# A change to a kernel

A Trainium2 kernel in Tile. Each change is traced through the code before it is run; then its result is given, and at the end why.

## The inputs

From the reference program:

~~~python
kernel_name = 'mk_prb_d1_jaxref_r8_fd708a'
_drawn_inputs = setup_inputs
def setup_inputs(seed: int=0):
    np.random.seed(seed)
    _w = jnp.asarray
    def _L0_attn_setup():
        import jax, jax.numpy as jnp
        import numpy as np
        N_HEADS = 16
        LOCAL_WINDOW = 64
        ROPE_BASE = 10000.0
        def _rotate_half(x):
            x1 = x[..., 0::2]
            x2 = x[..., 1::2]
            return jnp.stack((-x2, x1), axis=-1).reshape(x.shape)
        def _rope_cache(T, hd, dtype):
            half = hd // 2
            inv_freq = 1.0 / ROPE_BASE ** (jnp.arange(half, dtype=dtype) / half)
            t = jnp.arange(T, dtype=dtype)
            freqs = t[:, None] * inv_freq[None, :]
            cos = jnp.repeat(jnp.cos(freqs), 2, axis=-1)
            sin = jnp.repeat(jnp.sin(freqs), 2, axis=-1)
            return (cos, sin)
        key = jax.random.key(seed)
        k1, k2, k3, k4 = jax.random.split(key, 4)
        B, T, C = (2, 256, 128)
        x = jax.random.normal(k1, (B, T, C), dtype=jnp.float32)
        Wqkv = jax.random.normal(k2, (3 * C, C), dtype=jnp.float32) * 0.02
        Wproj = jax.random.normal(k3, (C, C), dtype=jnp.float32) * 0.02
        bproj = jax.random.normal(k4, (C,), dtype=jnp.float32) * 0.02
        return {'x': x, 'Wqkv': Wqkv, 'Wproj': Wproj, 'bproj': bproj}
    _L0_attn_in = _L0_attn_setup()
    def _L0_ffn_setup():
        import jax, jax.numpy as jnp
        import numpy as np
        NUM_EXPERTS = 8
        TOP_K = 2
        D = 128
        H = 4 * D
        B, S = (4, 256)
        key = jax.random.key(seed)
        ks = jax.random.split(key, 8)
        s = 0.02
        return {'x': jax.random.normal(ks[0], (B, S, D), dtype=jnp.float32), 'gate_w': jax.random.normal(ks[1], (NUM_EXPERTS, D), dtype=jnp.float32) * s, 'gate_b': jnp.zeros((NUM_EXPERTS,), dtype=jnp.float32), 'w1': jax.random.normal(ks[2], (NUM_EXPERTS, D, H), dtype=jnp.float32) * s, 'b1': jnp.zeros((NUM_EXPERTS, H), dtype=jnp.float32), 'w2': jax.random.normal(ks[3], (NUM_EXPERTS, H, D), dtype=jnp.float32) * s, 'b2': jnp.zeros((NUM_EXPERTS, D), dtype=jnp.float32)}
    _L0_ffn_in = _L0_ffn_setup()
    _d = {'L0_attn_x': _L0_attn_in['x'], 'L0_attn_Wqkv': _L0_attn_in['Wqkv'], 'L0_attn_Wproj': _L0_attn_in['Wproj'], 'L0_attn_bproj': _L0_attn_in['bproj'], 'L0_ffn_gate_w': _L0_ffn_in['gate_w'], 'L0_ffn_gate_b': _L0_ffn_in['gate_b'], 'L0_ffn_w1': _L0_ffn_in['w1'], 'L0_ffn_b1': _L0_ffn_in['b1'], 'L0_ffn_w2': _L0_ffn_in['w2'], 'L0_ffn_b2': _L0_ffn_in['b2']}
    _x0 = _d['L0_attn_x']
    _d['L0_attn_x'] = jax.random.normal(jax.random.fold_in(jax.random.key(seed), 1), (32, 256, 128), dtype=_x0.dtype)
    del _x0
    return _d
def setup_inputs(seed=0):
    import zlib
    import numpy as np
    out = dict(_drawn_inputs(seed))
    spreads = {'L0_ffn_gate_b': (0.0, 0.1), 'L0_ffn_b1': (0.0, 0.48), 'L0_ffn_b2': (0.0, 0.1)}
    factors = {'L0_attn_Wqkv': 6.39, 'L0_attn_Wproj': 6.27, 'L0_attn_bproj': 2.773}
    for name, (base, spread) in spreads.items():
        noise = np.random.default_rng([zlib.crc32(name.encode()), seed]).standard_normal(out[name].shape)
        drawn = base * np.exp(spread * noise) if base else spread * noise
        out[name] = jnp.asarray(drawn.astype(out[name].dtype))
    for name, factor in factors.items():
        out[name] = (out[name] * factor).astype(out[name].dtype)
    return out
~~~

## The kernel

This version passes the check below. Parts that the changes do not touch are left out, as marked.

~~~python
import math
from contextlib import ExitStack
import numpy as np
import concourse.bass as bass
import concourse.tile as tile
from concourse import mybir
from concourse.masks import make_identity
from concourse._compat import with_exitstack
F32 = mybir.dt.float32
I32 = mybir.dt.int32
BF16 = mybir.dt.bfloat16
AF = mybir.ActivationFunctionType
ALU = mybir.AluOpType
AX = mybir.AxisListType
PSUM = bass.MemoryType.PSUM
P = 128
NH = 16
HD = 8
WIN = 64
T = 256
NE = 8
# ... lines 22 to 24 left out
TB = 512
NT = TB // P
BT = 256
NB = 71
HB = 64
NR = HB + 12
# ... lines 31 to 39 left out
C_ALL = C_BLK + NB
def constants():
# ... lines 42 to 44 left out
    e = np.arange(NE)
    c[:, C_PRE : C_PRE + P] = p[:, None] < p[None, :]
    c[:, C_TIE : C_TIE + NE] = NE - e
    c[:, C_NUM : C_NUM + NE] = e
    c[:, C_BLK : C_BLK + NB] = np.arange(NB)
# ... lines 50 to 59 left out
        at = C_PICK + HB * i
        c[:HB, at : at + HB] = np.eye(HB, dtype=f)
        c[HB + 3 * i : HB + 3 * i + 3, at : at + HB] = 1
    half = HD // 2
    inv = f(1.0) / f(ROPE_BASE) ** (np.arange(half, dtype=f) / f(half))
    freq = np.arange(T, dtype=f)[None, :] * inv[p % 32 // 8][:, None]
    c[:, C_COS : C_COS + T] = np.cos(freq)
    c[:, C_SIN : C_SIN + T] = np.sin(freq)
    return c, np.zeros((P, 2 * P), f)
@with_exitstack
def tile_layer(
    ctx: ExitStack,
    tc: tile.TileContext,
    x: bass.AP,
    wqkv: bass.AP,
    wproj: bass.AP,
    bproj: bass.AP,
    gate_w: bass.AP,
    gate_b: bass.AP,
    w1: bass.AP,
    b1: bass.AP,
    w2: bass.AP,
    b2: bass.AP,
    cst: bass.AP,
    zero: bass.AP,
    out: bass.AP,
):
    nc = tc.nc
    B, _, D = x.shape
    H = w1.shape[2]
    NHC = H // P
    NU = B * T // TB
    NN = NU * NT
    xf = x.rearrange("b t d -> (b t) d")
    of = out.rearrange("b t d -> (b t) d")
    keep = ctx.enter_context(tc.tile_pool(name="keep", bufs=1))
    def kept(name, shape, dtype=F32):
        return keep.tile(shape, dtype, tag=name, name=name)
    ident = kept("ident", [P, P])
    make_identity(nc, ident)
    raw = ExitStack()
    rawp = raw.enter_context(tc.tile_pool(name="raw", bufs=1))
    wqkv_n = rawp.tile([P, 3, D], F32, tag="wqkv_n", name="wqkv_n")
    nc.sync.dma_start(out=wqkv_n, in_=wqkv.rearrange("(t p) c -> p t c", p=P))
    c = kept("c", [P, C_ALL])
    nc.scalar.dma_start(out=c, in_=cst)
    gw_n = rawp.tile([NE, D], F32, tag="gw_n", name="gw_n")
    nc.scalar.dma_start(out=gw_n, in_=gate_w)
    gb = kept("gb", [P, NE])
    nc.scalar.dma_start(out=gb, in_=gate_b.partition_broadcast(P))
    xs = []
    for u in range(NU):
        xu = kept(f"x{u}", [P, NT, D])
        nc.sync.dma_start(
            out=xu, in_=xf[u * TB : (u + 1) * TB, :].rearrange("(n p) d -> p n d", p=P)
        )
        xs.append(xu)
    wproj_n = rawp.tile([P, D], F32, tag="wproj_n", name="wproj_n")
    nc.scalar.dma_start(out=wproj_n, in_=wproj)
    b1_n = rawp.tile([NE * NHC, P], F32, tag="b1_n", name="b1_n")
    nc.scalar.dma_start(out=b1_n, in_=b1.rearrange("e (c p) -> (e c) p", p=P))
    bproj_b = kept("bproj_b", [P, D])
    nc.scalar.dma_start(out=bproj_b, in_=bproj.partition_broadcast(P))
    xs_d = tc.dram_tile([NB * BT, D], F32, name="xs_d")
# ... lines 124 to 132 stand in the diff
    wT = kept("wT", [P, 3, D])
    wrT = kept("wrT", [P, 2, D])
# ... lines 135 to 141 stand in the diff
    slot = kept("slot", [P, NN, 2], I32)
    exps = kept("exps", [1, NB], I32)
    b1_b = kept("b1_b", [P, NB, NHC])
    xnT = [kept(f"xnT{u}", [P, TB]) for u in range(NU)]
    with tc.tile_pool(name="ps_0", bufs=2, space=PSUM) as ps_0, raw:
        def setup(name):
            return ps_0.tile([P, 512], F32, tag="setup", name=name)
        pw = setup("pw")
        for t in range(3):
            nc.tensor.transpose(pw[:, t * D : (t + 1) * D], wqkv_n[:, t, :], ident)
        nc.vector.tensor_copy(wT[:, 2, :], pw[:, 2 * D : 3 * D])
        for t in range(2):
            natural = pw[:, t * D : (t + 1) * D].rearrange(
                "p (i s d) -> p i d s", i=4, s=4
            )
            pairs = wT[:, t, :].rearrange("p (i m two s) -> p i m two s", i=4, m=4, two=2)
            rpairs = wrT[:, t, :].rearrange("p (i m two s) -> p i m two s", i=4, m=4, two=2)
            nc.vector.tensor_copy(
                wT[:, t, :].rearrange("p (i d s) -> p i d s", i=4, d=HD), natural
# ... lines 161 to 164 left out
        nc.tensor.matmul(pw2[:, 0:NE], lhsT=gw_n, rhs=ident[0:NE, 0:NE], start=True, stop=True)
        nc.vector.tensor_copy(gwT, pw2[:, 0:NE])
        pw3 = setup("pw3")
        nc.tensor.transpose(pw3[:, 0:D], wproj_n, ident)
        nc.vector.tensor_copy(wpT, pw3[:, 0:D])
        pw4 = setup("pw4")
        n1 = NE * NHC
        nc.tensor.matmul(pw4[:, 0:n1], lhsT=b1_n, rhs=ident[0:n1, 0:n1], start=True, stop=True)
        nc.vector.tensor_copy(b1T, pw4[:, 0:n1])
    mq = kept("mq", [P, 2, 2 * HB], BF16)
    nc.vector.tensor_copy(
        mq, c[:, C_MQ : C_MQ + 4 * HB].rearrange("p (n k) -> p n k", n=2)
    )
    unit = kept("unit", [P, P], BF16)
    nc.vector.tensor_copy(unit, ident)
    unit2 = kept("unit2", [P, HB], BF16)
    nc.vector.tensor_copy(unit2[0:HB, :], ident[0:HB, 0:HB])
    nc.vector.tensor_copy(unit2[HB:P, :], ident[HB:P, HB:P])
    pick_i = kept("pick_i", [NR, 4, HB], BF16)
    nc.vector.tensor_copy(
# ... lines 185 to 229 stand in the diff
        def wide(a):
            return a.unsqueeze(2).to_broadcast([P, NN, NE])
        def col(at, n=NE):
            return c[:, at : at + n].unsqueeze(1).to_broadcast([P, NN, n])
        def highest(w, name):
            m = temp(f"m{name}", [P, NN])
            nc.vector.tensor_reduce(m, w, AX.X, ALU.max)
            oh = temp(f"oh{name}", [P, NN, NE])
            nc.vector.tensor_tensor(oh, w, wide(m), ALU.is_equal)
            yield
            nc.vector.tensor_mul(oh, oh, col(C_TIE))
            t = temp("t", [P, NN])
            nc.vector.tensor_reduce(t, oh, AX.X, ALU.max)
            yield
            nc.vector.tensor_tensor(oh, oh, wide(t), ALU.is_equal)
            return m, oh
        m0, oh0 = yield from highest(w_all, "0")
        rest = temp("rest", [P, NN, NE])
        nc.vector.scalar_tensor_tensor(rest, oh0, NEG, w_all, ALU.mult, ALU.add)
        m1, oh1 = yield from highest(rest, "1")
        ex = temp("ex", [P, NN])
        nc.vector.tensor_sub(ex, m1, m0)
        nc.scalar.activation(ex, ex, AF.Exp)
        den = temp("den", [P, NN])
        nc.vector.tensor_scalar_add(den, ex, 1.0)
        nc.vector.reciprocal(wts[:, :, 0], den)
        nc.vector.tensor_mul(wts[:, :, 1], wts[:, :, 0], ex)
        yield
        both = temp("both", [P, NN, NE])
        nc.vector.tensor_add(both, oh0, oh1)
        ones = temp("ones", [P, P])
        nc.gpsimd.memset(ones, 1.0)
        flat = both.rearrange("p n e -> p (n e)")
        pre = misc("pre")
        nc.tensor.matmul(pre, lhsT=c[:, C_PRE : C_PRE + P], rhs=flat, start=True, stop=True)
        tot = misc("tot")
        nc.tensor.matmul(tot, lhsT=ones, rhs=flat, start=True, stop=True)
        pre = pre.rearrange("p (n e) -> p n e", e=NE)
        tot = tot.rearrange("p (n e) -> p n e", e=NE)
        incl = temp("incl", [P, NN, NE])
        for e in range(NE):
            if e % 4 == 0:
                yield
            nc.vector.tensor_tensor_scan(
                incl[:, :, e], ones[:, 0:NN], tot[:, :, e], 0.0, ALU.mult, ALU.add
            )
        yield
        count = incl[:, NN - 1, :]
        nb_i = temp("nb_i", [P, NE], I32)
        nc.vector.tensor_scalar_add(nb_i, count, float(BT - 1))
        nc.vector.tensor_single_scalar(
            nb_i, nb_i, BT.bit_length() - 1, ALU.arith_shift_right
        )
        nb = temp("nb", [P, NE])
        nc.vector.tensor_copy(nb, nb_i)
        upto = temp("upto", [P, NE])
        nc.vector.tensor_tensor_scan(upto, ones[:, 0:NE], nb, 0.0, ALU.mult, ALU.add)
        first = temp("first", [P, NE])
        nc.vector.tensor_sub(first, upto, nb)
        yield
        row = temp("rest", [P, NN, NE])
        nc.vector.tensor_sub(row, incl, tot)
        nc.vector.tensor_add(row, pre, row)
        nc.vector.scalar_tensor_tensor(
            row, first.unsqueeze(1).to_broadcast([P, NN, NE]), float(BT), row, ALU.mult, ALU.add
        )
        at = temp("at", [P, NN, 2])
        for k, oh in enumerate((oh0, oh1)):
            yield
            nc.vector.tensor_mul(oh, oh, row)
            nc.vector.tensor_reduce(at[:, :, k], oh, AX.X, ALU.add)
        nc.vector.tensor_copy(slot, at)
        def blocks(a):
            return a.unsqueeze(1).to_broadcast([P, NB, NE])
        blk = c[:, C_BLK : C_BLK + NB].unsqueeze(2).to_broadcast([P, NB, NE])
        yield
        ohb = temp("ohb", [P, NB, NE])
        past = temp("past", [P, NB, NE])
        nc.vector.tensor_tensor(ohb, blk, blocks(first), ALU.is_ge)
        nc.vector.tensor_tensor(past, blk, blocks(upto), ALU.is_lt)
        nc.vector.tensor_mul(ohb, ohb, past)
        yield
        num = temp("num", [P, NB])
        nc.vector.tensor_mul(past, ohb, blocks(c[:, C_NUM : C_NUM + NE]))
        nc.vector.tensor_reduce(num, past, AX.X, ALU.add)
        nc.vector.tensor_copy(exps, num[0:1, :])
        b1e = b1T.rearrange("p (o e k) -> p o k e", o=1, e=NE)
        for k in range(NHC):
            yield
            nc.vector.tensor_mul(past, ohb, b1e[:, :, k, :].to_broadcast([P, NB, NE]))
            nc.vector.tensor_reduce(b1_b[:, :, k], past, AX.X, ALU.add)
    spread = []
    def spread_tile(n):
        for k in range(2):
            spread.append(
                nc.gpsimd.indirect_dma_start(
                    out=xs_d,
                    out_offset=bass.IndirectOffsetOnAxis(ap=slot[:, n, k : k + 1], axis=0),
                    in_=xns[n // NT][:, n % NT, :],
# ... lines 329 to 339 stand in the diff
                nc.gpsimd.memset(vst, 1.0)
                self.vsts.append(vst)
                km = fixed.tile([P, 4, HB + T], F32, tag=f"km{n}", name=f"km{n}")
                nc.gpsimd.memset(km, 0.0)
                self.kms.append(km)
                qm = fixed.tile([P, 4, T], F32, tag=f"qm{n}", name=f"qm{n}")
                nc.gpsimd.memset(qm, 0.0)
                self.qms.append(qm)
            for n in range(2):
                pair = []
                for o, kinds in enumerate(((own, nxt, own, nxt), (non, own, nxt, own))):
                    rs = fixed.tile([NR, 4, T], BF16, tag=f"rs{n}{o}", name=f"rs{n}{o}")
                    for j, kind in enumerate(kinds):
                        nc.vector.tensor_copy(
                            rs[0:HB, :, j * HB : (j + 1) * HB],
                            c[0:HB, kind].unsqueeze(1).to_broadcast([HB, 4, HB]),
                        )
                    pair.append(rs)
                self.rss.append(pair)
            self.qk = {}
            self.seqs = {}
        def misc(self, name, dtype=F32):
            return self.ps_m.tile(
                [P, 2048 // mybir.dt.size(dtype)], dtype, tag="misc", name=name
            )
        def project(self, u, t):
# ... lines 366 to 377 stand in the diff
            self.qk[u, t] = ra
        def alone(self, z, t):
            a = self.qk[z // 2, t][:, z % 2, :]
            to = (self.qms, self.kms)[t][z % 3]
            at = HB * t
            for s in range(4):
                nc.sync.dma_start(out=to[s::4, s, at : at + T], in_=a[s::4, :])
        def v(self, z):
            u, t0 = z // 2, z % 2 * T
            pv = self.misc(f"pv{z}")
            for n in range(2):
                nc.tensor.matmul(
                    pv[:, n * P : (n + 1) * P],
# ... lines 391 to 446 stand in the diff
            mx = self.seqs[z]["mx"]
            pc = self.work.tile([P, 2, 4, 4, 3], BF16, tag="pc", name=f"pc{z}")
            at = [pc[:, :, :, :, n].rearrange("p m s i -> p m i s") for n in range(3)]
            rest = self.work.tile([P, 2, 4, 4], F32, tag="rest", name=f"rest{z}")
            nc.vector.tensor_copy(at[0], mx)
            nc.vector.tensor_sub(rest, mx, at[0])
            nc.vector.tensor_copy(at[1], rest)
            nc.vector.tensor_sub(at[2], rest, at[1])
            self.seqs[z]["pc"] = pc
        def parts_rows(self, z):
            pc = self.seqs[z]["pc"]
            pm = self.misc(f"pm{z}", BF16)
            for s in range(4):
                for m in range(2):
                    nc.tensor.transpose(
# ... lines 462 to 543 stand in the diff
                    po[:, n * D : (n + 1) * D], lhsT=yT[:, n * P : (n + 1) * P], rhs=wpT,
                    start=True, stop=True,
# ... lines 546 to 595 stand in the diff
        tc.tile_pool(name="small", bufs=2) as small,
# ... lines 597 to 628 stand in the diff
    for i in done:
        tc.declare_no_dep(i, group="spread", reason="rows of their own")
    made = []
    with (
        tc.tile_pool(name="wt", bufs=3) as wt,
        tc.tile_pool(name="hid", bufs=2) as hid,
        tc.tile_pool(name="io", bufs=3) as io,
        tc.tile_pool(name="ps_h", bufs=4, space=PSUM) as ps_h,
        tc.tile_pool(name="ps_t", bufs=2, space=PSUM) as ps_t,
        tc.tile_pool(name="ps_o", bufs=2, space=PSUM) as ps_o,
        tc.manual_schedule(engines={mybir.EngineType.SP}),
    ):
        def load(b):
            e = nc.sync.value_load(exps[0:1, b : b + 1], min_val=0, max_val=NE - 1)
            x = io.tile([P, 2, D], F32, tag="xg", name=f"xg{b}")
            nc.sync.dma_start(out=x, in_=xs_d[b * BT : (b + 1) * BT, :].rearrange("(p n) d -> p n d", n=2))
            a = wt.tile([P, H], F32, tag="w1", name=f"w1_{b}")
            nc.sync.dma_start(out=a, in_=w1[bass.ds(e, 1), :, :].rearrange("o d h -> (o d) h"))
            z = wt.tile([P, NHC, D], F32, tag="w2", name=f"w2_{b}")
            nc.sync.dma_start(
                out=z, in_=w2[bass.ds(e, 1), :, :].rearrange("o (k p) d -> p (o k) d", p=P)
            )
            bias = wt.tile([P, D], F32, tag="b2", name=f"b2_{b}")
            nc.sync.dma_start(out=bias, in_=b2[bass.ds(e, 1), :].to_broadcast([P, D]))
            return x, a, z, bias
        def up(b, x, a):
            pt = ps_t.tile([P, BT], F32, tag="pt", name=f"pxg{b}")
            for n in range(2):
                nc.tensor.transpose(pt[:, n * P : (n + 1) * P], x[:, n, :], ident)
            xT = io.tile([P, BT], F32, tag="xT", name=f"xgT{b}")
            nc.vector.tensor_copy(xT, pt)
            h = hid.tile([P, NHC, BT], F32, tag="h", name=f"h{b}")
            for k in range(0, NHC, 2):
                ph = ps_h.tile([P, 2, BT], F32, tag="ph", name=f"ph{b}_{k}")
# ... lines 663 to 667 left out
                for j in range(2):
                    nc.scalar.activation(
                        h[:, k + j, :], ph[:, j, :], AF.Gelu, bias=b1_b[:, b, k + j : k + j + 1]
                    )
            return h
        def down(b, h, z, bias):
            po = ps_o.tile([P, 2, D], F32, tag="po", name=f"po{b}")
# ... lines 675 to 678 left out
                        start=(k == 0), stop=(k == NHC - 1),
                    )
            y = io.tile([P, 2, D], F32, tag="y", name=f"yg{b}")
            nc.vector.tensor_add(y, po, bias.unsqueeze(1).to_broadcast([P, 2, D]))
            made.append(
                nc.sync.dma_start(
                    out=ys_d[b * BT : (b + 1) * BT, :].rearrange("(p n) d -> p n d", n=2), in_=y
                )
            )
        last, ahead = None, [load(0), load(1)]
        for b in range(NB):
            x, a, z, bias = ahead.pop(0)
            h = up(b, x, a)
            if last is not None:
                down(*last)
            if b + 2 < NB:
# ... lines 695 to 701 stand in the diff
            for k in range(2):
                nc.gpsimd.indirect_dma_start(
# ... lines 704 to 709 stand in the diff
            nc.vector.scalar_tensor_tensor(
                r[:, j, :], y[:, j, 0, :], wts[:, n, 0:1], xs[u][:, j, :], ALU.mult, ALU.add
            )
# ... lines 713 to 736 stand in the diff
]
_OUTS = [((32, 256, 128), "float32")]
def kernel(**inputs):
    import concourse.bacc as _bacc
    import concourse.tile as _tile
    from concourse.bass_utils import run_bass_kernel_spmd as _run
    nc = _bacc.Bacc("TRN2", target_bir_lowering=False, num_devices=1)
    arrays, args = {}, []
    given = {name: np.ascontiguousarray(inputs[name]) for name in _INS}
    given["const_cols"], given["const_experts"] = constants()
    for name, a in given.items():
        arrays[f"in_{name}_dram"] = a
        args.append(
            nc.dram_tensor(
                f"in_{name}_dram", a.shape, mybir.dt.from_np(a.dtype), kind="ExternalInput"
            ).ap()
        )
    for i, (shape, dtype) in enumerate(_OUTS):
        dt = mybir.dt.from_np(np.dtype(dtype))
        args.append(nc.dram_tensor(f"out_{i}_dram", shape, dt, kind="ExternalOutput").ap())
# ... lines 757 to 760 left out
~~~

## The check

Each version is built for the chip and then run in the instruction-level simulator with its race detector on. The run must end, and the outputs must be finite and agree with the reference within bounds. A version can fail by a data race, a semaphore race, a deadlock, NaN or inf, wrong values, a read of memory that it has not written, or a refusal by the build. The simulator fills memory that was never written with NaN and refuses most reads of bytes that still belong to an earlier tile. Tile gives a tile its slot at its first write; tiles of one tag take their slots in the order in which the code first writes them, while other ready work may be reordered; a deadlock over slots is found when the kernel is built. The race detector takes semaphore waits and drains, with what follows from them, as order. Queue order serves between TensorE's matmuls and transposes, except in the row-tile case below; on another engine it does not order a compute instruction's write after an earlier compute instruction's read, whatever the distance. It also counts as data races, when nothing orders them, two engines on one PSUM bank and 32-partition quadrant, reads included; two matmuls from different row tiles of one tiling mode into one bank and quadrant; and two Pool instructions in which different Q7 cores both read or both write the same 16 partitions, the cores being counted from each operand's start partition. A wait on an engine's compute instruction covers its earlier compute instructions. Most reads of SBUF or PSUM bytes last written under another tensor's name are refused, padding included.

## Change 1, to the kernel above

~~~diff
--- before.py
+++ after.py
@@ -124,9 +124,11 @@
     ys_d = tc.dram_tile([NB * BT, D], F32, name="ys_d")
     nought = rawp.tile([P, 2 * D], F32, tag="nought", name="nought")
     nc.sync.dma_start(out=nought, in_=zero)
-    for n in range(NB):
+    for n in range(0, NB, 8):
+        m = min(8, NB - n)
         nc.sync.dma_start(
-            out=xs_d[n * BT : (n + 1) * BT, :].rearrange("(p n) d -> p (n d)", n=2), in_=nought
+            out=xs_d[n * BT : (n + m) * BT, :].rearrange("(j p n) d -> p j (n d)", j=m, n=2),
+            in_=nought.unsqueeze(1).to_broadcast([P, m, 2 * D]),
         )
     cos = c[:, C_COS : C_COS + T].unsqueeze(1).to_broadcast([P, 2, T])
     sin = c[:, C_SIN : C_SIN + T].unsqueeze(1).to_broadcast([P, 2, T])
@@ -135,7 +137,7 @@
     gwT = kept("gwT", [P, NE])
     wpT = kept("wpT", [P, D])
     b1T = kept("b1T", [P, NE * NHC])
-    nhalf = kept("nhalf", [P, 4 * NT])
+    nhalf = kept("nhalf", [P, NT])
     nc.gpsimd.memset(nhalf, -0.5)
     w_all = kept("w_all", [P, NN, NE])
     wts = kept("wts", [P, NN, 2])
@@ -185,45 +187,43 @@
         pick_i, c[0:NR, C_PICK : C_PICK + 4 * HB].rearrange("p (i k) -> p i k", i=4)
     )
     own, nxt, non = (slice(C_MK + HB * n, C_MK + HB * (n + 1)) for n in range(3))
-    def norm(us, small, misc):
-        n4 = len(us) * NT
-        st = small.tile([P, n4, 6], F32, tag="st", name=f"st{us[0]}")
-        mv = small.tile([P, n4, 2], F32, tag="mv", name=f"mv{us[0]}")
-        for n in range(n4):
-            nc.vector.bn_stats(st[:, n, :], xs[us[n // NT]][:, n % NT, :])
+    def norm(u, small, misc):
+        st = small.tile([P, NT, 6], F32, tag="st", name=f"st{u}")
+        mv = small.tile([P, NT, 2], F32, tag="mv", name=f"mv{u}")
+        for n in range(NT):
+            nc.vector.bn_stats(st[:, n, :], xs[u][:, n, :])
             nc.vector.bn_aggr(mv[:, n, :], st[:, n, :])
-        ve = small.tile([P, n4], F32, tag="ve", name=f"ve{us[0]}")
+        ve = small.tile([P, NT], F32, tag="ve", name=f"ve{u}")
         nc.vector.tensor_scalar_add(ve, mv[:, :, 1], EPS)
-        rstd = small.tile([P, n4], F32, tag="rstd", name=f"rstd{us[0]}")
-        nc.gpsimd.tensor_tensor(rstd, ve, nhalf[:, 0:n4], ALU.pow)
-        off = small.tile([P, n4], F32, tag="off", name=f"off{us[0]}")
+        rstd = small.tile([P, NT], F32, tag="rstd", name=f"rstd{u}")
+        nc.gpsimd.tensor_tensor(rstd, ve, nhalf, ALU.pow)
+        yield
+        off = small.tile([P, NT], F32, tag="off", name=f"off{u}")
         nc.vector.scalar_tensor_tensor(off, mv[:, :, 0], -1.0, rstd, ALU.mult, ALU.mult)
-        for u in us:
-            xn = xns[u]
-            for n in range(NT):
-                m = (u - us[0]) * NT + n
-                nc.scalar.activation(
-                    xn[:, n, :], xs[u][:, n, :], AF.Identity,
-                    bias=off[:, m : m + 1], scale=rstd[:, m : m + 1],
-                )
-            nc.gpsimd.tensor_add(
-                xs[u], xs[u], bproj_b.unsqueeze(1).to_broadcast([P, NT, D])
-            )
-            pt = misc(f"pt{u}")
-            for n in range(NT):
-                nc.tensor.transpose(pt[:, n * P : (n + 1) * P], xn[:, n, :], ident)
-            nc.vector.tensor_copy(xnT[u], pt)
-            pg = misc(f"pg{u}")
-            for n in range(NT):
-                nc.tensor.matmul(
-                    pg[:, n * NE : (n + 1) * NE], lhsT=xnT[u][:, n * P : (n + 1) * P],
-                    rhs=gwT, start=True, stop=True,
-                )
-            nc.vector.tensor_add(
-                w_all[:, u * NT : (u + 1) * NT, :],
-                pg[:, 0 : NT * NE].rearrange("p (n e) -> p n e", e=NE),
-                gb.unsqueeze(1).to_broadcast([P, NT, NE]),
-            )
+        xn = xns[u]
+        for n in range(NT):
+            nc.scalar.activation(
+                xn[:, n, :], xs[u][:, n, :], AF.Identity,
+                bias=off[:, n : n + 1], scale=rstd[:, n : n + 1],
+            )
+        nc.gpsimd.tensor_add(xs[u], xs[u], bproj_b.unsqueeze(1).to_broadcast([P, NT, D]))
+        yield
+        pt = misc(f"pt{u}")
+        for n in range(NT):
+            nc.tensor.transpose(pt[:, n * P : (n + 1) * P], xn[:, n, :], ident)
+        nc.scalar.copy(xnT[u], pt)
+        yield
+        pg = misc(f"pg{u}")
+        for n in range(NT):
+            nc.tensor.matmul(
+                pg[:, n * NE : (n + 1) * NE], lhsT=xnT[u][:, n * P : (n + 1) * P],
+                rhs=gwT, start=True, stop=True,
+            )
+        nc.vector.tensor_add(
+            w_all[:, u * NT : (u + 1) * NT, :],
+            pg[:, 0 : NT * NE].rearrange("p (n e) -> p n e", e=NE),
+            gb.unsqueeze(1).to_broadcast([P, NT, NE]),
+        )
     def route(rt, misc):
         def temp(name, shape, dtype=F32):
             return rt.tile(shape, dtype, tag=name, name=name)
@@ -329,11 +329,12 @@
                     in_offset=None,
                 )
             )
+    EN = mybir.EngineType
+    IN_ORDER = {EN.PE, EN.DVE, EN.Activation, EN.SP}
     class Attention:
         def __init__(self, us, pools):
             self.us = us
-            self.work, self.ps_m, self.ps_y, ps_s, fixed = pools
-            self.ss = ps_s.tile([P, 4, 2, 2, P], F32, tag="ss", name="ss")
+            self.work, self.ps_m, self.ps_y, self.ps_s, fixed = pools
             self.vsts, self.kms, self.qms, self.rss = [], [], [], []
             for n in range(3):
                 vst = fixed.tile([P, 3, 4, 2, 32], F32, tag=f"vst{n}", name=f"vst{n}")
@@ -366,12 +367,12 @@
             name = "qk"[t]
             a = self.misc(f"p{name}{u}")
             nc.tensor.matmul(a, lhsT=wT[:, t, :], rhs=xnT[u], start=True, stop=True)
+            b = self.misc(f"pr{name}{u}")
+            nc.tensor.matmul(b, lhsT=wrT[:, t, :], rhs=xnT[u], start=True, stop=True)
             ra = self.work.tile(
                 [P, 2, T], F32, tag=f"{name}T", name=f"{name}T{u}", bufs=2 + t
             )
             nc.vector.tensor_mul(ra, a.rearrange("p (b t) -> p b t", t=T), cos)
-            b = self.misc(f"pr{name}{u}")
-            nc.tensor.matmul(b, lhsT=wrT[:, t, :], rhs=xnT[u], start=True, stop=True)
             rb = self.work.tile([P, 2, T], F32, tag="rot", name=f"rot{name}{u}")
             nc.vector.tensor_mul(rb, b.rearrange("p (b t) -> p b t", t=T), sin)
             nc.gpsimd.tensor_add(ra, ra, rb)
@@ -391,56 +392,57 @@
                     lhsT=xnT[u][:, t0 + n * P : t0 + (n + 1) * P],
                     rhs=wT[:, 2, :], start=True, stop=True,
                 )
-            vst = self.vsts[z % 3]
-            flat = vst.rearrange("p n i o k -> p (n i o k)")
-            step = flat.ap[-1][0]
-            to = bass.AP(
-                tensor=flat.tensor, offset=flat.offset,
-                ap=[flat.ap[0], [512 * step, 2], [64 * step, 4], [48 * step, 2], [step, 16]],
-            )
-            for n in range(2):
+            for rows, tiles, frm in (
+                (slice(0, P), slice(0, 2), slice(0, 2)),
+                (slice(0, HB), slice(2, 3), slice(1, 2)),
+                (slice(HB, P), slice(2, 3), slice(0, 1)),
+            ):
+                flat = self.vsts[z % 3][rows, tiles].rearrange("p n i o k -> p (n i o k)")
+                step = flat.ap[-1][0]
+                n = tiles.stop - tiles.start
                 nc.scalar.copy(
-                    bass.AP(tensor=to.tensor, offset=to.offset + 512 * step * n,
-                            ap=[to.ap[0]] + [list(x) for x in to.ap[2:]]),
-                    pv[:, n * P : (n + 1) * P].rearrange("p (i o k) -> p i o k", o=2, k=16),
-                )
-            for n, rows in ((2, slice(0, HB)), (0, slice(HB, P))):
-                nc.sync.dma_start(
-                    out=vst[rows, 1, :, :, :].rearrange("p i o k -> p (i o k)"),
-                    in_=vst[rows, n, :, :, :].rearrange("p i o k -> p (i o k)"),
-                )
-        def high(self, z, m, o):
+                    bass.AP(
+                        tensor=flat.tensor, offset=flat.offset,
+                        ap=[flat.ap[0], [64 * step, 4 * n], [48 * step, 2], [step, 16]],
+                    ),
+                    pv[rows, frm.start * P : frm.stop * P].rearrange(
+                        "p (i o k) -> p i o k", o=2, k=16
+                    ),
+                )
+        def high(self, z, m, ip):
             q, km = self.qk[z // 2, 0][:, z % 2, :], self.kms[z % 3]
-            ps = self.ss[:, :, 0, :, :]
+            ps = self.ps_s.tile([P, 2, 4, P], F32, tag="sh", name=f"sh{z}_{m}{ip}")
             def masks():
-                for i in range(4):
-                    half = slice(HB * (i % 2), HB * (i % 2) + HB)
+                for ii in range(2):
+                    half = slice(HB * ii, HB * ii + HB)
                     for h in range(2):
                         which = 0 if m == 0 and h == 0 else 1
                         nc.tensor.matmul(
-                            ps[HB * h : HB * h + HB, i, :, :],
+                            ps[HB * h : HB * h + HB, ii, :, :],
                             lhsT=unit2[half, :],
-                            rhs=mq[half, which, :].unsqueeze(1).to_broadcast([HB, 2, 2 * HB]),
+                            rhs=mq[half, which, :].unsqueeze(1).to_broadcast([HB, 4, 2 * HB]),
                             start=True, stop=False, skip_group_check=True,
                         )
             def scores():
                 for h in range(2):
                     t = 2 * m + h
-                    for i in range(4):
-                        r = slice(32 * i, 32 * i + 32)
+                    for ii in range(2):
+                        r = slice(32 * (2 * ip + ii), 32 * (2 * ip + ii) + 32)
                         nc.tensor.matmul(
-                            ps[HB * h : HB * h + HB, i, :, :],
+                            ps[HB * h : HB * h + HB, ii, :, :],
                             lhsT=q[r, t * HB : (t + 1) * HB],
-                            rhs=km[r, 2 * o : 2 * o + 2, t * HB : (t + 2) * HB],
+                            rhs=km[r, :, t * HB : (t + 2) * HB],
                             start=False, stop=True, skip_group_check=True,
                         )
+                        yield
             def drain():
-                if (m, o) == (0, 0):
+                if (m, ip) == (0, 0):
                     self.seqs[z] = dict(
                         mx=self.work.tile([P, 2, 4, 4], F32, tag="mx", name=f"mx{z}")
                     )
                 nc.vector.tensor_reduce(
-                    self.seqs[z]["mx"][:, m, :, 2 * o : 2 * o + 2], ps, AX.X, ALU.max, negate=True
+                    self.seqs[z]["mx"][:, m, 2 * ip : 2 * ip + 2, :], ps, AX.X, ALU.max,
+                    negate=True,
                 )
             return masks, scores, drain
         def parts(self, z):
@@ -462,82 +464,78 @@
                         pm[HB:NR, s * T + m * P : s * T + m * P + P],
                         pc[:, m, s, :, :].rearrange("p i n -> p (i n)"), unit,
                     )
-            rs = self.rss[z % 2]
-            nc.scalar.copy(
-                rs[0][HB:NR, :, :], pm[HB:NR, :].rearrange("p (s t) -> p s t", s=4)
-            )
-            nc.sync.dma_start(out=rs[1][HB:NR, :, :], in_=rs[0][HB:NR, :, :])
-        def less(self, z, n, o):
+            for rs in self.rss[z % 2]:
+                nc.scalar.copy(
+                    rs[HB:NR, :, :], pm[HB:NR, :].rearrange("p (s t) -> p s t", s=4)
+                )
+        def less(self, z, n, ip):
             k, qm, rs = self.qk[z // 2, 1][:, z % 2, :], self.qms[z % 3], self.rss[z % 2]
-            ps = self.ss[:, :, 1, :, :]
-            hs = slice(2 * o, 2 * o + 2)
+            ps = self.ps_s.tile([P, 2, 4, P], F32, tag="sl", name=f"sl{z}_{n}{ip}")
             def masks():
-                for i in range(4):
+                for ii in range(2):
                     for e in range(2):
                         nc.tensor.matmul(
-                            ps[HB * e : HB * e + HB, i, :, :],
-                            lhsT=pick_i[:, i, :], rhs=rs[e][:, hs, n * P : (n + 1) * P],
+                            ps[HB * e : HB * e + HB, ii, :, :],
+                            lhsT=pick_i[:, 2 * ip + ii, :],
+                            rhs=rs[e][:, :, n * P : (n + 1) * P],
                             start=True, stop=False, skip_group_check=True,
                         )
             def scores():
                 does = ((0, 0, 0, P), (1, 1, HB, P)) if n == 0 else (
                     (0, 2, 0, P), (1, 1, 0, HB), (1, 3, HB, P))
                 for e, kt, lo, hi in does:
-                    for i in range(4):
-                        r = slice(32 * i, 32 * i + 32)
+                    for ii in range(2):
+                        r = slice(32 * (2 * ip + ii), 32 * (2 * ip + ii) + 32)
                         nc.tensor.matmul(
-                            ps[HB * e : HB * e + HB, i, :, lo:hi],
+                            ps[HB * e : HB * e + HB, ii, :, lo:hi],
                             lhsT=k[r, kt * HB : (kt + 1) * HB],
-                            rhs=qm[r, hs, n * P + lo : n * P + hi],
+                            rhs=qm[r, :, n * P + lo : n * P + hi],
                             start=False, stop=True, skip_group_check=True,
                         )
+                        yield
             def drain():
-                pr = self.work.tile([P, 4, 2, P], F32, tag="pr", name=f"pr{z}_{n}{o}")
+                pr = self.work.tile([P, 2, 4, P], F32, tag="pr", name=f"pr{z}_{n}{ip}", bufs=3)
                 nc.scalar.activation(pr, ps, AF.Exp, scale=1.0 / math.sqrt(HD))
-                self.seqs[z]["pr", n, o] = pr
+                self.seqs[z]["pr", n, ip] = pr
             return masks, scores, drain
-        def values(self, z, n, o):
-            if o == 0:
-                self.seqs[z]["py", n] = self.ps_y.tile(
-                    [P, 4, P], F32, tag="y", name=f"y{z}_{n}"
-                )
-            py, pr = self.seqs[z]["py", n], self.seqs[z]["pr", n, o]
-            for tile_, lo, hi in ((0, 0, P),) if n == 0 else ((1, 0, HB), (2, HB, P)):
-                for i in range(4):
-                    nc.tensor.matmul(
-                        py[32 * i : 32 * i + 32, 2 * o : 2 * o + 2, lo:hi],
-                        lhsT=self.vsts[z % 3][:, tile_, i, o, :],
-                        rhs=pr[:, i, :, lo:hi],
-                        start=True, stop=True, skip_group_check=True,
-                    )
-            if o == 1:
-                self.divide(z, n)
-        def divide(self, z, n):
+        def values(self, z, n):
             q = self.seqs[z]
+            py = self.ps_y.tile([P, 4, P], F32, tag="y", name=f"y{z}_{n}")
+            for tile_, lo, hi in ((0, 0, P),) if n == 0 else ((2, 0, HB), (1, HB, P)):
+                for o in range(2):
+                    for i in range(4):
+                        nc.tensor.matmul(
+                            py[32 * i : 32 * i + 32, 2 * o : 2 * o + 2, lo:hi],
+                            lhsT=self.vsts[z % 3][:, tile_, i, o, :],
+                            rhs=q["pr", n, i // 2][:, i % 2, 2 * o : 2 * o + 2, lo:hi],
+                            start=True, stop=True, skip_group_check=True,
+                        )
             if n == 0:
-                q["yT"] = self.work.tile([P, T], F32, tag="yT", name=f"yT{z}")
-            yt = self.work.tile([P, 4, 4, 32], F32, tag="yt", name=f"yt{z}_{n}")
-            flat = yt.rearrange("p s n k -> p (s n k)")
-            nc.vector.transpose(flat, q["py", n].rearrange("p s t -> p (s t)"))
+                q["yt"] = self.work.tile([P, 4, 8, 32], F32, tag="yt", name=f"yt{z}", bufs=1)
+            nc.vector.transpose(
+                q["yt"][:, :, 4 * n : 4 * n + 4, :].rearrange("p s n k -> p s (n k)"), py
+            )
+        def divide(self, z):
+            flat = self.seqs[z]["yt"].rearrange("p s n k -> p (s n k)")
             step = flat.ap[-1][0]
             def view(at, ap):
                 return bass.AP(
                     tensor=flat.tensor, offset=flat.offset + at * step,
                     ap=[flat.ap[0]] + [[x * step, y] for x, y in ap],
                 )
-            rc = self.work.tile([P, 4, 4], F32, tag="rc", name=f"rc{z}_{n}")
-            nc.vector.reciprocal(rc, view(30, [(120, 4), (32, 4)]))
-            yn = self.work.tile([P, 4, 4, HD], F32, tag="yn", name=f"yn{z}_{n}")
+            rc = self.work.tile([P, 4, 8], F32, tag="rc", name=f"rc{z}")
+            nc.vector.reciprocal(rc, view(30, [(248, 4), (32, 8)]))
+            yn = self.work.tile([P, 8, 4, HD], F32, tag="yn", name=f"yn{z}", bufs=1)
             nc.vector.tensor_mul(
                 yn.rearrange("p n s d -> p s n d"),
-                view(0, [(136, 4), (32, 4), (1, HD)]),
-                rc.unsqueeze(3).to_broadcast([P, 4, 4, HD]),
-            )
-            nc.vector.transpose(
-                q["yT"][:, n * P : (n + 1) * P], yn.rearrange("p n s d -> p (n s d)")
-            )
+                view(0, [(264, 4), (32, 8), (1, HD)]),
+                rc.unsqueeze(3).to_broadcast([P, 4, 8, HD]),
+            )
+            yT = self.work.tile([P, T], F32, tag="yT", name=f"yT{z}")
+            nc.vector.transpose(yT, yn.rearrange("p n s d -> p (n s d)"))
+            self.seqs[z]["yT"] = yT
         def end(self, z):
-            u, b, yT = z // 2, z % 2, self.seqs[z]["yT"]
+            u, b, yT = z // 2, z % 2, self.seqs.pop(z)["yT"]
             po = self.misc(f"pj{z}")
             for n in range(2):
                 nc.tensor.matmul(
@@ -546,50 +544,56 @@
                 )
             xb = xs[u][:, 2 * b : 2 * b + 2, :]
             nc.vector.tensor_add(xb, po[:, 0 : 2 * D].rearrange("p (n d) -> p n d", d=D), xb)
-            del self.seqs[z]
         def run(self, beside):
             us = self.us
             first, stop = 2 * us[0], 2 * us[-1] + 2
-            for t in range(2):
+            for t in (1, 0):
                 self.project(us[0], t)
             self.alone(first, 1)
-            held = None
-            for z in range(first, stop + 2):
+            for z in range(first, stop + 4):
+                def live(y):
+                    return first <= y < stop
                 for r in range(4):
-                    m, o = r // 2, r % 2
-                    hi = self.high(z, m, o) if z < stop else None
+                    hi = self.high(z, r // 2, r % 2) if live(z) else None
                     lz, ln = (z - 2, 1) if r < 2 else (z - 1, 0)
-                    lo = self.less(lz, ln, o) if first <= lz < stop else None
+                    lo = self.less(lz, ln, 1 - r % 2) if live(lz) else None
                     both = [w for w in (hi, lo) if w is not None]
                     for w in both:
                         w[0]()
-                    for w in both:
-                        w[1]()
+                    going = [w[1]() for w in both]
+                    while going:
+                        going = [g for g in going if next(g, going) is not going]
                     for w in both:
                         w[2]()
-                    if held is not None:
-                        self.values(*held)
-                        held = None
-                    if lo is not None:
-                        held = (lz, ln, o)
-                    if r == 0 and first <= z - 1 < stop:
-                        self.parts_rows(z - 1)
-                    if z < stop:
-                        if r == 0:
+                    u = z // 2 + 1
+                    if r == 0:
+                        if live(z - 2):
+                            self.values(z - 2, 0)
+                        if live(z - 1):
+                            self.parts_rows(z - 1)
+                    if r == 1:
+                        if live(z):
                             self.v(z)
-                        u = z // 2 + 1
-                        if z % 2 == 1 and u in us and r < 2:
-                            self.project(u, r)
-                        if r == 2 and z + 1 < stop:
+                        if live(z - 3):
+                            self.end(z - 3)
+                        if z % 2 == 1 and live(z) and u in us:
+                            self.project(u, 0)
+                        if live(z) and live(z + 1):
                             self.alone(z + 1, 1)
-                        if r == 2:
+                    if r == 2:
+                        if live(z - 2):
+                            self.values(z - 2, 1)
+                            self.divide(z - 2)
+                        if live(z):
                             self.alone(z, 0)
-                    if r == 3 and z < stop:
-                        self.parts(z)
-                    if r == 3 and first <= z - 2 < stop:
-                        self.end(z - 2)
-                    beside(z, r)
-            assert held is None
+                    if r == 3:
+                        if live(z):
+                            self.parts(z)
+                        if z % 2 == 0 and live(z) and u in us:
+                            self.project(u, 1)
+                    next(beside, None)
+            for _ in beside:
+                pass
     NA = 9
     with (
         tc.tile_pool(name="xnp", bufs=1) as xnp,
@@ -597,32 +601,32 @@
         tc.tile_pool(name="rt", bufs=1) as rt,
     ):
         xns = [xnp.tile([P, NT, D], F32, tag=f"xn{u}", name=f"xn{u}") for u in range(NU)]
-        todo = list(range(1, NU))
-        state = {}
-        def beside(a, z, r):
-            if todo:
-                norm([todo.pop(0)], small, a.misc)
-            elif "route" not in state:
-                state["route"] = route(rt, a.misc)
-                state["tiles"] = list(range(NN))
-            elif state["route"] is not None:
-                if next(state["route"], "end") == "end":
-                    state["route"] = None
-            elif state["tiles"]:
-                for n in range(2):
-                    if state["tiles"]:
-                        spread_tile(state["tiles"].pop(0))
+        def sort(misc):
+            going = []
+            for u in range(1, NU):
+                going.append(norm(u, small, misc))
+                going = [g for g in going if next(g, going) is not going]
+                yield
+            while going:
+                going = [g for g in going if next(g, going) is not going]
+                yield
+            yield from route(rt, misc)
+            for n in range(NN):
+                spread_tile(n)
+                if n % 2:
+                    yield
         with (
             tc.tile_pool(name="fixed", bufs=1) as fixed,
             tc.tile_pool(name="work", bufs=2) as work,
             tc.tile_pool(name="ps_m", bufs=2, space=PSUM) as ps_m,
             tc.tile_pool(name="ps_s", bufs=1, space=PSUM) as ps_s,
             tc.tile_pool(name="ps_y", bufs=2, space=PSUM) as ps_y,
+            tc.manual_schedule(engines=IN_ORDER),
         ):
             a = Attention(list(range(NA)), (work, ps_m, ps_y, ps_s, fixed))
-            norm([0], small, a.misc)
-            a.run(lambda z, r: beside(a, z, r))
-        assert not state["tiles"]
+            for _ in norm(0, small, a.misc):
+                pass
+            a.run(sort(a.misc))
     done = [i.ins for i in spread]
     for i in done:
         tc.add_to_no_dep_group("spread", i)
@@ -695,7 +699,7 @@
                 ahead.append(load(b + 2))
             last = (b, h, z, bias)
         down(*last)
-    fin = ctx.enter_context(tc.tile_pool(name="fin", bufs=2))
+    fin = ctx.enter_context(tc.tile_pool(name="fin", bufs=3))
     def collect(u):
         y = fin.tile([P, NT, 2, D], F32, tag="yc", name=f"yc{u}")
         for j in range(NT):
@@ -704,6 +708,9 @@
                     out=y[:, j, k, :], out_offset=None, in_=ys_d,
                     in_offset=bass.IndirectOffsetOnAxis(ap=slot[:, u * NT + j, k : k + 1], axis=0),
                 )
+            yield
+        yield
+        yield
         r = fin.tile([P, NT, D], F32, tag="r", name=f"r{u}")
         for j in range(NT):
             n = u * NT + j
@@ -713,24 +720,30 @@
             nc.vector.scalar_tensor_tensor(
                 r[:, j, :], y[:, j, 1, :], wts[:, n, 1:2], r[:, j, :], ALU.mult, ALU.add
             )
+            yield
         nc.sync.dma_start(
             out=of[u * TB : (u + 1) * TB, :].rearrange("(n p) d -> p n d", p=P), in_=r
         )
-    left = list(range(NU))
+    def collect_all():
+        going = []
+        for u in range(NU):
+            going.append(collect(u))
+            for _ in range(NT):
+                going = [g for g in going if next(g, going) is not going]
+                yield
+        while going:
+            going = [g for g in going if next(g, going) is not going]
+            yield
     with (
         tc.tile_pool(name="fixed", bufs=1) as fixed,
         tc.tile_pool(name="work", bufs=2) as work,
         tc.tile_pool(name="ps_m", bufs=2, space=PSUM) as ps_m,
         tc.tile_pool(name="ps_s", bufs=1, space=PSUM) as ps_s,
         tc.tile_pool(name="ps_y", bufs=2, space=PSUM) as ps_y,
+        tc.manual_schedule(engines=IN_ORDER),
     ):
         a = Attention(list(range(NA, NU)), (work, ps_m, ps_y, ps_s, fixed))
-        def after(z, r):
-            if r == 3 and left and (left[0] < NA or 2 * left[0] + 1 <= z - 2):
-                collect(left.pop(0))
-        a.run(after)
-    for u in left:
-        collect(u)
+        a.run(collect_all())
 _INS = [
     "L0_attn_x", "L0_attn_Wqkv", "L0_attn_Wproj", "L0_attn_bproj", "L0_ffn_gate_w",
     "L0_ffn_gate_b", "L0_ffn_w1", "L0_ffn_b1", "L0_ffn_w2", "L0_ffn_b2",
~~~

### Trace

Step 1. Hunks in order.
- `xs_d` zero fill: 9 DMAs of up to 8 blocks, with a broadcast source. `nhalf` shrinks to [P, NT].
- `norm` becomes a generator for one `u`, with three yields. The `xnT` copy moves to ScalarE.
- `IN_ORDER` is added. `ss` gives way to tags `sh` and `sl` in `ps_s`.
- `project` allocates `a` and `b` before their readers.
- `v` writes `vst` by three ScalarE copies. `high` and `less` work by pairs `ip`, and their scores are generators.
- `parts_rows` copies to both `rs`. `values` and `divide` use one `yt` per sequence.
- `run`: new order, and `next(beside, None)` once per `r`.
- `sort` replaces the old `beside`. `manual_schedule(engines=IN_ORDER)` is placed around both attention phases.
- `fin` gets bufs=3. `collect` becomes a generator, driven by `collect_all`.

Step 2. Zero fill. n=0 covers rows 0 to 2047 with j=8, p=128, n=2. The last trip is n=64 with m=min(8, 7)=7, rows 16384 to 18175, and 71*256=18176. Only the source repeats; each destination row is named once. The coverage is exact.

Step 3. `nhalf` is [P, 4], and `rstd` and `ve` are [P, NT] = [P, 4]. The shapes agree, and GpSimd reads SBUF only.

Step 4. PSUM space. `ps_m` has 2 banks. `sh` is [P, 2, 4, 128] fp32 = 4096 bytes, 2 banks, and `sl` the same. `ps_y` has 2. The sum is 8 banks, exactly full. The two `ii` halves fall in separate banks, so scores of different 32-row tiles go to different banks within a pair.

Step 5. `vst` layout. Tiles 0 and 1 take pv halves 0 and 1. Tile 2 takes rows 0-63 from half 1 and rows 64-127 from half 0. `values` for n=1 reads `((2, 0, HB), (1, HB, P))`, where the old code read tile 1 (mixed) and tile 2 (half 1). The roles are swapped consistently. The copied columns are the 16-wide pieces with steps 64 and 48, and the memset gives the rest.

Step 6. `divide`. In `yt`, s steps 256. The denominator lies at 30 - 8s, so the step is 248. The values lie at 8s, so the step is 264. Both views agree with the old 120 and 136 on a 128 step. `yt[:, :, 4n:4n+4, :]` merges n and k at step 32, so the transpose output has shape [P, 4, 128], like `py`.

Step 7. Is `xnT[u]` ready for `project`? Count calls of `beside` from 0 at z=0, r=0. `norm(u)` starts at call u-1 and writes `xnT[u]` at call u+1. `project(u, 0)` is at z=2u-1, r=1, step 8u-3. For u=1 that is step 5 against call 2, and for u=8 it is step 61 against call 9. The producer always comes first, for `project(u, 1)` too, which is at z=2u-2, r=3, step 8u-5: for u=1 that is step 3 against call 2.

Step 8. `collect` against `end` in the second phase. `end(2u+1)` is at step 8u-55, and the first `scalar_tensor_tensor` of `collect(u)` is in call 4u+6. For u=15 that is step 65 against call 66, so the residual is complete in program order.

Step 9. `misc` slots under the fixed order. `misc` has tag "misc" and `bufs=2`. Which tiles live over a yield? In `norm`, `pt` and `pg` are read before the next yield. `project` takes two and reads both at once, before any third. In `route`:
`pre = misc("pre")`, `tot = misc("tot")`, then `for e in range(NE): if e % 4 == 0: yield`.
The last readers are `nc.vector.tensor_sub(row, incl, tot)` and `nc.vector.tensor_add(row, pre, row)`. Between allocation and those readers stand four yields: e=0, e=4, the one before `count`, and the one before `row`. Both slots are therefore occupied over four steps of `run`.

Step 10. Which steps? The loop over u=1..15 takes calls 0 to 14. `norm(15)` runs its remaining stages in calls 15, 16 and 17. `route` starts in call 18. Two yields in each `highest` and one after `wts` give calls 18 to 22. `pre` and `tot` are written in call 23, which stops at the e=0 yield. Scans 0-3 are in call 24, scans 4-7 in 25, `count` to `first` in 26, and the readers of `row` in 27.

Step 11. Step 24 is z=6, r=0. Before call 24, `run` does `self.parts_rows(5)`, whose `pm = self.misc("pm5", BF16)` is first written by `nc.tensor.transpose`. It is the third misc tile, so it needs the slot of `pre` or of `tot`. Those slots are free only after the `tensor_add` and the `tensor_sub` on VectorE in call 27. The transposes on TensorE must wait for one of them.

Step 12. Can VectorE reach call 27? Under the old context there was no `manual_schedule` here, so the scans and `row` could move ahead of attention work. Now `IN_ORDER = {EN.PE, EN.DVE, EN.Activation, EN.SP}` fixes both queues as the code writes them. Step 25 (z=6, r=1) issues the masks and scores of `high(6, 0, 1)` on TensorE, behind the blocked `pm5` transposes. Its `drain` issues `nc.vector.tensor_reduce(... ps ...)` on VectorE, which needs those matmuls and stands before call 27's `tensor_add`. The circle is: `pm5` transposes wait for the release of `pre` or `tot`; the release waits for `tensor_add` or `tensor_sub` in call 27; that stands behind the step-25 reduce; the reduce waits for the step-25 scores; those stand behind the `pm5` transposes.

Step 13. Is there an escape? No other slot frees, since `tot` is read in call 27 as well. z - 1 = 5 is live (stop is 18), so `parts_rows(5)` does run. A shift of the call count would not help: any four consecutive steps hold an r=0 and an r=1, each with misc allocations. The body of `route` is printed, and no line copies `pre` or `tot` out early.

Step 14. Remaining places. In `project`, `a` and `b` fill both slots but are read by VectorE immediately, with nothing between. `fin` only grows by small tiles. `sh` and `sl` have one slot each; their readers are issued in the same step, before the next allocation. The `spread` writes come after the `slot` copy and cover all 64 tiles, since `for _ in beside: pass` drains what is left.

Step 15. Weighing. Values, layouts and coverage came out consistent. The one fault is the slot cycle of steps 9 to 12, which depends on no timing and would be met when Tile schedules the first attention phase, before any simulation. The doubt left is whether `manual_schedule` holds engines strictly to the written order; the name `IN_ORDER` and the interleaving of the generators point to that. The forecast is a deadlock over the `misc` slots, reported by the build.

Verdict before the run: it deadlocks (chance of passing: 7 in 100).

### Result

The version deadlocked.

~~~text
DeadlockException: Deadlock detected!
Tile pm5_1729 (needed by I-1730, InstMatmult from kernel.py::463) is waiting for a slot of tag 'misc' of pool 'ps_m' (bufs=2); all of that tag's slots are held by pre_1689, tot_1691.
If the tiles on a line above must be live at the same time, raise bufs= for their tag or give some of them another tag.
  line 770, in kernel: with _tile.TileContext(nc) as tc:
~~~

## Trying a fix

Steps 9 to 12 found it: `pre_1689` and `tot_1691` are the route tiles holding both `misc` slots (bufs=2) of `ps_m`, and `pm5_1729`, needed by I-1730, is the blocked third. Here both are to be emptied before the first scan yield; dead `both` and `rest` storage suffices.

~~~diff
--- before.py
+++ after.py
@@ -267,4 +267,7 @@
         pre = pre.rearrange("p (n e) -> p n e", e=NE)
         tot = tot.rearrange("p (n e) -> p n e", e=NE)
+        row = temp("rest", [P, NN, NE])
+        nc.vector.tensor_copy(row, pre)
+        nc.vector.tensor_copy(both, tot)
         incl = temp("incl", [P, NN, NE])
         for e in range(NE):
@@ -272,5 +275,5 @@
                 yield
             nc.vector.tensor_tensor_scan(
-                incl[:, :, e], ones[:, 0:NN], tot[:, :, e], 0.0, ALU.mult, ALU.add
+                incl[:, :, e], ones[:, 0:NN], both[:, :, e], 0.0, ALU.mult, ALU.add
             )
         yield
@@ -288,7 +291,6 @@
         nc.vector.tensor_sub(first, upto, nb)
         yield
-        row = temp("rest", [P, NN, NE])
-        nc.vector.tensor_sub(row, incl, tot)
-        nc.vector.tensor_add(row, pre, row)
+        nc.vector.tensor_add(row, row, incl)
+        nc.vector.tensor_sub(row, row, both)
         nc.vector.scalar_tensor_tensor(
             row, first.unsqueeze(1).to_broadcast([P, NN, NE]), float(BT), row, ALU.mult, ALU.add
~~~

VectorE now reads `pre` and `tot` in call 23, before any later `misc` allocation, so both slots come free without call 27. No SBUF is added: `both` is rewritten after its two matmuls, and the earlier `rest` is dead by then. The counts are small integers, exact in fp32. The remaining risk is a fault that the deadlock hid, such as the three-dimensional `transpose` operands; a pass is likelier. Chance of passing: 80 in 100.

The patched version passed the check.

The pass confirms that emptying `pre` and `tot` in call 23 ends the deadlock, and that `row` keeps its value; the patched version was not run on a chip. It cures the fault for the check and keeps every yield and the fixed queue order. It gives up nothing of the change and adds two VectorE copies. Dropping the four yields would be another place to mend. No run tested a single edit alone, so none shows that both slots had to be emptied.

## Why change 1 failed

The deciding rule comes from `tc.manual_schedule(engines=IN_ORDER)`: TensorE and VectorE keep the written order, so a slot's last reader cannot pass an earlier instruction of its own queue that waits, directly or through other instructions, for that slot. The kernel before the change had the same yields, the same two slots and `parts_rows` at r == 0. It lacked that context around attention, so the route's ready VectorE work could likely go ahead.

On a chip. The build stops while the instructions are being ordered, so no program exists and nothing reaches a chip.

The trace in hindsight. Steps 9 to 12 hold and decided it. The message settles that both slots were still held when the third tile was wanted. Step 15's doubt about strict order is answered in effect, though the message does not name the VectorE instruction in the circle. The clean findings of steps 2 to 8 and 14 were not all tested by the failing build; the patched version keeps those lines and passed.

To carry over. When a change puts interleaved generators under `manual_schedule`, list each tile, in PSUM or SBUF, that stays live across a yield. Where the steps in between ask for more slots of its tag than remain, check whether its last reader stands, on an engine of fixed order, behind work that waits for such a slot.
